# A change to a kernel

A Trainium2 kernel in raw Bass. Each change is traced through the code before it is run; then its result is given, and at the end why.

## The inputs

From the reference program:

~~~python
kernel_name = 'mk_gnn_preln_d1_gnn_r8_87a6ae'
_drawn_inputs = setup_inputs
def setup_inputs(seed: int=0):
    np.random.seed(seed)
    _w = jnp.asarray
    def _rec_inputs():
        import jax
        import jax.numpy as jnp
        _gk = jax.random.key(seed)
        x = -0.0005121 + 1.001 * jax.random.normal(jax.random.fold_in(_gk, 1), (6250, 64), jnp.float32)
        src = jax.random.randint(jax.random.fold_in(_gk, 2), (200000,), 0, 6250, jnp.int32)
        dst = jax.random.randint(jax.random.fold_in(_gk, 3), (200000,), 0, 6250, jnp.int32)
        _o = jnp.argsort(dst, stable=True)
        src = src[_o]
        dst = dst[_o]
        edge_attr_64 = -7.08334e-05 + 0.999895 * jax.random.normal(jax.random.fold_in(_gk, 11), (200000, 64), jnp.float32)
        return (x, src, dst, edge_attr_64)
    x, src, dst, edge_attr_64 = _rec_inputs()
    def _L0_gnn_setup():
        import jax, jax.numpy as jnp
        import numpy as np
        N_BONDS = 6250
        N_EDGES = 75000
        BOND_DIM = 64
        SPH_DIM = 64
        UNITS = 64
        key = jax.random.key(seed)
        k1, k2, k3, k4, k5 = jax.random.split(key, 5)
        bond_features = jax.random.normal(k1, (N_BONDS, BOND_DIM), dtype=jnp.float32)
        edges_sph_features = jax.random.normal(k2, (N_EDGES, SPH_DIM), dtype=jnp.float32)
        seg = jnp.sort(jax.random.randint(k3, (N_EDGES,), 0, N_BONDS, dtype=jnp.int32))
        nbr = jax.random.randint(k4, (N_EDGES,), 0, N_BONDS, dtype=jnp.int32)
        edges_neighbor = jnp.stack([seg, nbr], axis=1)
        kernel = jax.random.normal(k5, (BOND_DIM + SPH_DIM, UNITS), dtype=jnp.float32) * 0.05
        bias = jnp.zeros((UNITS,), dtype=jnp.float32)
        return {'bond_features': bond_features, 'edges_sph_features': edges_sph_features, 'edges_neighbor': edges_neighbor, 'kernel': kernel, 'bias': bias}
    _L0_gnn_all = _L0_gnn_setup()
    _L0_gnn_in = {k: v for k, v in _L0_gnn_all.items() if k in ('kernel', 'bias')}
    del _L0_gnn_all
    return {'x': x, 'src': src, 'dst': dst, 'edge_attr_64': edge_attr_64, 'L0_gnn_kernel': _L0_gnn_in['kernel'], 'L0_gnn_bias': _L0_gnn_in['bias']}
def setup_inputs(seed=0):
    import zlib
    import numpy as np
    out = dict(_drawn_inputs(seed))
    spreads = {'L0_gnn_bias': (0.0, 0.426)}
    factors = {}
    for name, (base, spread) in spreads.items():
        noise = np.random.default_rng([zlib.crc32(name.encode()), seed]).standard_normal(out[name].shape)
        drawn = base * np.exp(spread * noise) if base else spread * noise
        out[name] = jnp.asarray(drawn.astype(out[name].dtype))
    for name, factor in factors.items():
        out[name] = (out[name] * factor).astype(out[name].dtype)
    return out
~~~

## The kernel

This version passes the check below. Parts that the changes do not touch are left out, as marked.

~~~python
import concourse.bass as bass
from concourse import mybir
from contextlib import ExitStack
N_NODES, N_EDGES, F, P = 6250, 200000, 64, 128
BLOCKS = -(-N_NODES // P)
LAST = N_NODES - (P - 1) * BLOCKS
PARTS = ((0, LAST), (LAST, BLOCKS))
WIDE = 112
HW_ROWS = P * BLOCKS
PAIR = 2 * F
PAIRS = -(-BLOCKS // 2)
GROUP = 512 // PAIR
GROUPS = -(-PAIRS // GROUP)
STORE_AT = 5
CHUNK_J = 8
CHUNK = CHUNK_J * P
CHUNKS = N_EDGES // CHUNK
# ... lines 18 to 50 stand in the diff
HALF = NODES // 2
COLS = 2 * P
UNIT_GROUPS = ((0, 8), (8, 16), (16, UNITS))
GROUPS_2 = len(UNIT_GROUPS)
# ... lines 55 to 80 stand in the diff
            return ctx.enter_context(nc.sbuf_tensor(name, shape, dt))
        def sem(name):
            return ctx.enter_context(nc.semaphore(name))
# ... lines 84 to 89 stand in the diff
        span_no = sb("span_no", [P, 1], fp32)
        iota_row = sb("iota_row", [P, ROWS, 2], bf16)
        iota_bucket = sb("iota_bucket", [P, BUCKETS, CHUNK_J], bf16)
        iota_slot = sb("iota_slot", [P, SLOTS, 2], bf16)
        iota_node = sb("iota_node", [P, COLS, 2], bf16)
# ... lines 95 to 109 stand in the diff
        tab_bucket = sb("tab_bucket", [P, CHUNKS + 1, CHUNK_J], bf16)
        tab_key = sb("tab_key", [P, CHUNKS + 1, CHUNK_J], bf16)
# ... lines 112 to 123 stand in the diff
        cover = sb("cover", [P, 3], fp32)
        fit = sb("fit", [1, BUCKETS + 1], fp32)
        bad = sb("bad", [1, 1], i32)
        attr_in = [sb(f"attr_in{b}", [P, CHUNK_J, F], fp32) for b in range(2)]
# ... lines 128 to 134 stand in the diff
        xb = xpart[0:HALF, :].rearrange("p (i h f) -> p i h f", h=2, f=F)
        stage = sb("stage", [P, W_HW3], fp32)
        ht = stage[:, 0:PAIRS * P].rearrange("p (t c) -> p t c", c=P)
        guess = stage[:, 0:W_TAB]
# ... lines 139 to 142 left out
        row_out = [[stage[:, rows_at + (b * QS + q) * ROW_W // 2:rows_at + (b * QS + q + 1) * ROW_W // 2].bitcast(bf16)
# ... lines 144 to 148 left out
        turn_parts = sb("turn_parts", [P, W_LN], fp32)
        hw = turn_parts[:, :].rearrange("p (b f) -> p b f", f=F)
        ln_sq = hw
        in_parts = [turn_parts[:, b * W_PARTS:(b + 1) * W_PARTS] for b in range(2)]
# ... lines 153 to 161 stand in the diff
        dst_chunk = shared[:, 2 * CHUNK:4 * CHUNK].bitcast(i32).rearrange("p (g e) -> p g e", e=CHUNK)
        chunk_f = shared[:, 4 * CHUNK:8 * CHUNK].rearrange("p (q g e) -> p q g e", q=2, e=CHUNK)
# ... lines 164 to 170 stand in the diff
        hot_at = 2 * W_YIN
        node_hot = [shared[:, hot_at + sum(W_HOT[:g]):hot_at + sum(W_HOT[:g + 1])].bitcast(bf16).rearrange(
            "p (n m d) -> p n m d", m=COLS, d=2) for g in range(GROUPS_2)]
        keys = [sb(f"keys{b}", [P, UNITS // 2, EACH, 2], bf16) for b in range(2)]
# ... lines 175 to 184 left out
        f_src, f_move, f_dup = (shared[:, f_at + i * CHUNK_J:f_at + (i + 1) * CHUNK_J] for i in range(3))
        f_to_dst, f_to_src = (shared[:, f_at + (3 + i) * CHUNK_J:f_at + (4 + i) * CHUNK_J].bitcast(i32)
                              for i in range(2))
        ps = ctx.enter_context(nc.psum_tensor("ps", [P, 8, 512], fp32))
# ... lines 189 to 195 stand in the diff
        ps_dest = ps[:, 2, 400:400 + QS]
        ps_rank = ps[:, 3, 0:BUCKETS * CHUNK_J].rearrange("p (b j) -> p b j", j=CHUNK_J)
# ... lines 198 to 204 stand in the diff
        hw_dram = nc.dram_tensor("hw_dram", [HW_ROWS, HML], bf16, kind="Internal").ap()
        rel_dram = nc.dram_tensor("rel_dram", [TURNS, 2, 2, QS * P], bf16, kind="Internal").ap()
        acc = nc.dram_tensor("acc", [N_NODES + P, F], fp32, kind="Internal").ap()
# ... lines 208 to 210 left out
        pads_clear = sem("pads_clear")
# ... lines 212 to 214 left out
        zeroed = sem("zeroed")
# ... lines 216 to 233 left out
        first_ready = sem("first_ready")
# ... lines 235 to 238 left out
        src_used = sem("src_used")
# ... lines 240 to 244 left out
        bounds_laid = sem("bounds_laid")
        steps_laid = sem("steps_laid")
        bounds_turned = sem("bounds_turned")
        steps_turned = sem("steps_turned")
        bounds_kept = sem("bounds_kept")
# ... lines 250 to 275 left out
        pick_ready = sem("pick_ready")
# ... lines 277 to 280 left out
        row_kept = sem("row_kept")
# ... lines 282 to 358 left out
        def further(eng, before, body, after=None):
# ... lines 360 to 372 left out
        def _(sp):
            sp.wait_ge(rest_clear, 2)
            for rows, arr, landed in ((src_chunk, src, src_in), (dst_chunk, dst, dst_in)):
                at = (TURNS - 1) * 2 * CHUNK
# ... lines 377 to 394 left out
            def load_run(turn, b):
                c = turn * 2 + b
                base = sp.value_load(base_row[0:1, bass.ds(c, 1)], min_val=0, max_val=N_NODES - SPAN)
# ... lines 398 to 411 left out
            for i in range(BUCKETS):
                at = REGION0 + i * STRIDE + FEWEST
# ... lines 414 to 421 left out
            at = STORE_AT * GROUP * 2
# ... lines 423 to 443 left out
            def load_bucket(i, b, r):
                at = i * STRIDE + REGION0
# ... lines 446 to 476 left out
            def give():
                sp.wait_ge(f_added, F_ALL * (CHUNKS + 1))
                sp.dma_start(out, acc[0:N_NODES, :]).then_inc(f_copied, 16)
# ... lines 480 to 482 left out
        def _(pool):
            pos = dict(allow_small_or_imprecise_dtypes=True)
# ... lines 485 to 487 left out
            nc.gpsimd.memset(w_h2[:, :], 0.0).then_inc(w_clear, 1)
            nc.gpsimd.memset(ident[:, :], 0.0)
# ... lines 490 to 495 stand in the diff
            nc.gpsimd.memset(mask2[:, :, :], 1.0)
            for b in range(2):
                nc.gpsimd.memset(run_in[b][:, :, :], 0.0)
            nc.gpsimd.memset(ones[:, :], 1.0).then_inc(consts, 1)
            pool.wait_ge(consts, 1)
            nc.gpsimd.affine_select(out=ident[:, :], in_=ident[:, :], pattern=[[-1, P]], base=0,
                                    channel_multiplier=1, compare_op=ALU.not_equal, fill=1.0)
            nc.gpsimd.affine_select(out=ident_b[:, :], in_=ident_b[:, :], pattern=[[-1, P]], base=0,
                                    channel_multiplier=1, compare_op=ALU.not_equal, fill=1.0)
            nc.gpsimd.affine_select(out=sooner[:, :], in_=sooner[:, :], pattern=[[1, P]], base=0,
                                    channel_multiplier=-1, compare_op=ALU.is_gt, fill=0.0)
            nc.gpsimd.affine_select(out=sooner_f[:, :], in_=sooner_f[:, :], pattern=[[1, TURNS]], base=0,
                                    channel_multiplier=-1, compare_op=ALU.is_gt, fill=0.0)
# ... lines 509 to 529 stand in the diff
            nc.gpsimd.iota(iota_node[:, :, :], pattern=[[1, 2], [2, P], [0, 2]], base=0, channel_multiplier=0,
                           **pos).then_inc(nodes_known, 1)
            pool.wait_ge(base_first, 1)
            pool.wait_ge(dst_ready, 1)
            for g in range(2):
                nc.gpsimd.tensor_tensor(
                    rel_t[:, g, :].rearrange("t (h q p) -> t h q p", h=2, q=QS),
# ... lines 537 to 551 stand in the diff
            def scatter(turn, b, n, odd):
                c = turn * 2 + b
                pool.wait_ge(row_ready, c + 1)
                for q in range(QS):
                    pool.wait_ge(row_kept, QS * c + q + 1)
                    until(pool, added[b][q], 16 * turn)
                    pool.nop(nofuse=True)
                    nc.gpsimd.indirect_dma_start(
                        out=bins[:, :],
                        out_offset=bass.IndirectOffsetOnAxis(ap=to_row[odd][b][0:SENT, q:q + 1], axis=0),
                        in_=row_out[b][q][0:SENT, :], in_offset=None).then_inc(added[b][q], 16)
            chunks(pool, scatter)
            def add_further(c, n):
                pool.wait_ge(f_idx, c + 1)
                pool.nop(nofuse=True)
                for j in range(CHUNK_J):
                    nc.gpsimd.indirect_dma_start(
                        out=f_hw3[0:n, j, :], out_offset=None, in_=hw_dram,
                        in_offset=bass.IndirectOffsetOnAxis(ap=f_to_dst[0:n, j:j + 1], axis=0)).then_inc(f_rows, 16)
# ... lines 571 to 574 left out
                for j in range(CHUNK_J):
                    until(pool, f_added, F_ALL * c + 16 * j)
                    pool.nop(nofuse=True)
                    nc.gpsimd.indirect_dma_start(
                        out=acc[:, :], out_offset=bass.IndirectOffsetOnAxis(ap=f_to_src[0:n, j:j + 1], axis=0),
                        in_=f_y[0:n, j, :], in_offset=None, compute_op=ALU.add).then_inc(f_added, 16)
            further(pool, None, add_further)
        @block.scalar
        def _(act):
# ... lines 584 to 592 left out
            act.dma_start(bias_b[:, :], bias.rearrange("(a f) -> a f", a=1).broadcast_to([P, F])).then_inc(bias_in, 16)
            act.wait_ge(src_in, 64)
            nc.scalar.copy(chunk_f[0:TURNS, 0, 0, :], src_chunk[0:TURNS, 0, :]).then_inc(src_ready[0], 1)
# ... lines 596 to 606 left out
            def keep_hw(g):
                b0, b1 = g * GROUP * 2, min((g + 1) * GROUP * 2, BLOCKS)
                act.wait_ge(hw_ready, g + 1)
                nc.scalar.copy(hw[:, b0:b1, :].rearrange("p b f -> p (b f)"),
                               ps[:, 6 + g % 2, 0:(b1 - b0) * F]).then_inc(hw_kept, 1)
            for g in range(GROUPS):
# ... lines 613 to 615 left out
                nc.scalar.copy(ht[0:rows, g * GROUP:g * GROUP + n, :].rearrange("p t c -> p (t c)"),
                               ps[0:rows, g % 2, 0:n * P]).then_inc(ht_kept, 1)
# ... lines 618 to 620 left out
            at = STORE_AT * GROUP * 2
            act.wait_ge(hw_kept, GROUPS)
            act.wait_ge(rel_stored, 16)
            for b0, b1 in ((0, at), (at, BLOCKS)):
                nc.scalar.copy(hw3[:, b0:b1, 0:F], hw[:, b0:b1, :]).then_inc(hw_high, 1)
            for i, (b0, b1) in enumerate(((0, at), (at, BLOCKS))):
                act.wait_ge(hw_rest, i + 1)
# ... lines 628 to 646 stand in the diff
                until(act, y_ready, c - 1)
                nc.scalar.copy(zt[b], ps_t).then_inc(t_kept, 1)
            def keep_y(turn, b, odd):
# ... lines 650 to 652 left out
                nc.scalar.copy(parts[b][:, 0, :, 0:F], ps_y.rearrange("p q (h f) -> p (q h) f", h=2)).then_inc(y_kept, 1)
# ... lines 654 to 656 left out
            def keep(turn, b, n, odd):
                c = turn * 2 + b
                with_next(turn, b, odd, keep_y)
                with_second(turn, b, odd, keep_t)
                for q in range(QS):
# ... lines 662 to 670 stand in the diff
            keep_y(0, 0, 0)
            chunks(act, keep)
# ... lines 673 to 680 left out
            def keep_further(c, n):
                act.wait_ge(f_turned_ready, c + 1)
                nc.scalar.copy(f_turned[:, :, 0:n], turned_place(2)[0:F, :, 0:n]).then_inc(f_turned_kept, 1)
                act.wait_ge(f_summed, c + 1)
                nc.scalar.copy(f_y[0:n, :, :], ps[0:n, 7, :].rearrange("p (j f) -> p j f", f=F)).then_inc(f_kept, 1)
            further(act, None, keep_further)
        @block.vector
        def _(vec):
            links = [0]
            def link(ins):
                links[0] += 1
                ins.then_inc(dve, 1)
                vec.wait_ge(dve, links[0])
# ... lines 694 to 699 left out
            for b0, b1 in PARTS:
                nc.vector.tensor_tensor(ln[:, b0:b1, :], xres[:, b0:b1, :],
                                        ln_m[:, b0:b1].unsqueeze(2).broadcast_to([P, b1 - b0, F]),
                                        ALU.subtract).then_inc(ln_centred, 1)
# ... lines 704 to 722 left out
            for i in range(len(B_PIECES) - 1):
# ... lines 724 to 732 left out
                if i < len(PARTS):
# ... lines 734 to 736 left out
                    nc.vector.scalar_tensor_tensor(ln[:, b0:b1, :], ln[:, b0:b1, :], 0.0,
                                                   ln_rstd[:, b0:b1].unsqueeze(2).broadcast_to([P, b1 - b0, F]),
                                                   ALU.max, ALU.mult).then_inc(h_ready, 1)
            nc.vector.scalar_tensor_tensor(flat[2], flat[1], -float(NODES), flat[0], ALU.mult, ALU.add
                                           ).then_inc(src_used, 1)
# ... lines 742 to 748 left out
            at = STORE_AT * GROUP * 2
            for i, (b0, b1) in enumerate(((0, at), (at, BLOCKS))):
                vec.wait_ge(hw_high, i + 1)
                nc.vector.tensor_tensor(ln[:, b0:b1, :], hw[:, b0:b1, :], hw3[:, b0:b1, 0:F],
                                        ALU.subtract).then_inc(hw_rest, 1)
            for i, (b0, b1) in enumerate(((0, at), (at, BLOCKS))):
                vec.wait_ge(hw_mid, i + 1)
                nc.vector.tensor_tensor(hw3[:, b0:b1, 2 * F:HML], ln[:, b0:b1, :], hw3[:, b0:b1, F:2 * F],
                                        ALU.subtract).then_inc(hw_low, 1)
# ... lines 758 to 772 left out
            first = first_row[:, :, 0:BUCKETS]
            nc.vector.tensor_tensor(rows2, sums2, rows2, ALU.subtract)
# ... lines 775 to 810 stand in the diff
                c = turn * 2 + b
                vec.wait_ge(rel_landed[b], 32 * (turn + 1))
                until(vec, y_ready, c - 1)
                nc.vector.tensor_scalar(span_t[b], rel_in[b], span_no[:, 0:1], None, ALU.is_equal).then_inc(span_ready, 1)
# ... lines 815 to 823 stand in the diff
                vec.wait_ge(rank_ready, c + 1)
                nc.vector.tensor_tensor(hits[:, :, :], ps_rank,
                                        hot[:, bass.ds(c, 1), :, :].rearrange("p c b j -> p (c b) j"),
                                        ALU.mult).then_inc(hits_ready, 1)
                vec.wait_ge(y_kept, c + 1)
                nc.vector.tensor_tensor(parts[b][:, 1, :, 0:F], parts[b][:, 0, :, 0:F], upper[b][:, 0, :, 0:F],
                                        ALU.subtract).then_inc(rest_ready, 1)
# ... lines 831 to 836 left out
                nc.vector.tensor_tensor(upper[b][:, 2, :, 0:F], parts[b][:, 1, :, 0:F], upper[b][:, 1, :, 0:F],
                                        ALU.subtract).then_inc(low_ready, 1)
# ... lines 839 to 856 stand in the diff
                with_next(turn, b, odd, prepare)
                with_second(turn, b, odd, compare_rows)
            def add_bias():
                vec.wait_ge(bias_in, 16)
                vec.wait_ge(xb_in, 32)
                link(nc.vector.tensor_tensor(xb.rearrange("p i h f -> p (i h) f"), xb.rearrange("p i h f -> p (i h) f"),
                                             bias_b[0:HALF, :].unsqueeze(1).broadcast_to([HALF, 2 * BUCKETS, F]),
# ... lines 864 to 870 stand in the diff
            prepare(0, 0, 0)
# ... lines 872 to 880 left out
            nc.vector.tensor_reduce(cover[:, 2:3], cover[:, 0:2], AX.X, ALU.add).then_inc(covered, 1)
            vec.wait_ge(cover_total, 1)
            nc.vector.tensor_scalar(bad[0:1, 0:1], ps_cover, fit[:, BUCKETS:BUCKETS + 1], N_EDGES + BUCKETS - 0.5,
                                    ALU.add, ALU.is_lt).then_inc(bad_ready, 1)
# ... lines 885 to 893 left out
            def hot_bucket(i, b, r):
                for g, (u0, u1) in enumerate(UNIT_GROUPS):
# ... lines 896 to 898 left out
                    nc.vector.tensor_tensor(node_hot[g],
# ... lines 900 to 903 left out
                                            ALU.is_equal).then_inc(n_hot_ready, 1)
# ... lines 905 to 914 left out
            def compare_further(c, n):
                until(vec, f_added, F_ALL * c)
                at = bass.ds(c, 1)
# ... lines 918 to 934 left out
                nc.vector.tensor_reduce(f_dup[0:n, :], f_earlier[0:n, :, 0:n], AX.X, ALU.add).then_inc(f_dup_ready, 1)
                vec.wait_ge(f_dup_ready, c + 1)
                vec.wait_ge(f_move_ready, c + 1)
                nc.vector.scalar_tensor_tensor(f_dup[0:n, :], f_dup[0:n, :], 1.0, f_move[0:n, :], ALU.min,
                                               ALU.mult).then_inc(f_away, 1)
                vec.wait_ge(f_away, c + 1)
                nc.vector.tensor_tensor(f_to_src[0:n, :], f_dup[0:n, :], f_src[0:n, :], ALU.add).then_inc(f_to, 1)
                vec.wait_ge(f_rows, F_ALL * (c + 1))
                nc.vector.tensor_tensor(f_hw[0:n, :, :], f_hw3[0:n, :, 0:F], f_hw3[0:n, :, F:2 * F],
                                        ALU.add).then_inc(f_joined, 1)
                vec.wait_ge(f_joined, 2 * c + 1)
                nc.vector.tensor_tensor(f_hw[0:n, :, :], f_hw[0:n, :, :], f_hw3[0:n, :, 2 * F:HML],
                                        ALU.add).then_inc(f_joined, 1)
# ... lines 948 to 954 left out
        def _(pe):
# ... lines 956 to 970 left out
            for g in range(2):
                last = nc.tensor.matmul(ps_base[:, g, :], base_f[0:TURNS, g:g + 1].broadcast_to([TURNS, P]),
                                        ident[0:TURNS, 0:TURNS], start=True, stop=True)
            last.then_inc(base_turned, 1)
# ... lines 975 to 983 stand in the diff
                for t in range(g * GROUP, min((g + 1) * GROUP, PAIRS)):
# ... lines 985 to 1009 left out
            count(2)
# ... lines 1011 to 1020 stand in the diff
                until(pe, hits_ready, c)
# ... lines 1022 to 1027 stand in the diff
                c = turn * 2 + b
                pe.wait_ge(near_ready, c + 1)
                until(pe, row_ready, c)
# ... lines 1031 to 1039 stand in the diff
            def turn_attr(turn, b, odd):
                c = turn * 2 + b
# ... lines 1042 to 1050 left out
            def multiply(turn, b, q):
# ... lines 1052 to 1058 left out
                at = ps_y[:, q, :].rearrange("p (h f) -> p h f", h=2)
# ... lines 1060 to 1065 left out
            def pack(turn, b, n, q):
                c = turn * 2 + b
# ... lines 1068 to 1082 stand in the diff
                with_second(turn, b, odd, turn_attr)
                with_next(turn, b, odd, rank)
                with_next(turn, b, odd, find_rows)
                for q in range(QS):
                    pack(turn, b, n, q)
                    if q > 0:
# ... lines 1089 to 1106 stand in the diff
            for b in range(2):
                for q in range(QS):
# ... lines 1109 to 1112 left out
            nc.tensor.matmul(ps_cover, cover[:, 2:3], ones[:, :], start=True, stop=True).then_inc(cover_total, 1)
# ... lines 1114 to 1170 left out
~~~

## The check

Each version is built for the chip and then run in the instruction-level simulator with its race detector on. The run must end, and the outputs must be finite and agree with the reference within bounds. A version can fail by a data race, a semaphore race, a deadlock, NaN or inf, wrong values, a read of memory that it has not written, or a refusal by the build. The simulator fills memory that was never written with NaN and refuses most reads of bytes that still belong to an earlier tile. The race detector takes semaphore waits and drains, with what follows from them, as order. Queue order serves between TensorE's matmuls and transposes, except in the row-tile case below; on another engine it does not order a compute instruction's write after an earlier compute instruction's read, whatever the distance. It also counts as data races, when nothing orders them, two engines on one PSUM bank and 32-partition quadrant, reads included; two matmuls from different row tiles of one tiling mode into one bank and quadrant; and two Pool instructions in which different Q7 cores both read or both write the same 16 partitions, the cores being counted from each operand's start partition. A wait on an engine's compute instruction covers its earlier compute instructions. Most reads of SBUF or PSUM bytes last written under another tensor's name are refused, padding included.

## Change 1, to the kernel above

~~~diff
--- before.py
+++ after.py
@@ -18,33 +18,30 @@
 REST = N_EDGES - CHUNKS * CHUNK
 REST_P = REST // CHUNK_J
 TURNS = (CHUNKS + 1) // 2
-TILES = 2 * CHUNK_J
 SPAN = 63
 HML = 3 * F
 BUCKETS, NODES = 25, 250
 EACH = 3
-ROWS = (P + BUCKETS * (EACH - 1)) // EACH
+ROWS = (2 * P + BUCKETS * (EACH - 1)) // EACH
 SLOTS = EACH * ROWS
+SLOT0 = -P
 SIDE = P // 2
 QS = CHUNK_J // 2
-BOTH = 2 * ROWS
-SENT = 120
-IDLE_ROWS = 16
+TWOS = 2 * QS
+SENT = 7 * P // 8
 EDGE_W = F + 1
 PARTS_W = 3 * EDGE_W
 ROW_USED = EACH * PARTS_W
 ROW_W = ROW_USED + 3
 IDS = BUCKETS + 1
-ID_PAD = 32
 NEVER = 1000.0
-UNITS = 26
+UNITS = 24
 CAP = UNITS * P
 ZONE_U = 3
 FEWEST = CAP - ZONE_U * P
-MOST_IN_TILE = -(-P // EACH)
-assert SENT - BOTH <= IDLE_ROWS
-STRIDE = CAP + (TILES + 1) * MOST_IN_TILE
-REGION0 = TILES * SIDE + 2 * QS * IDLE_ROWS
+MOST_IN_TWO = -(-2 * P // EACH)
+STRIDE = CAP + (TWOS + 1) * MOST_IN_TWO
+REGION0 = TWOS * P
 BIN_ROWS = REGION0 + BUCKETS * STRIDE
 ZERO_BY = 2
 MAGIC = 1.5 * 2.0 ** 23
@@ -55,26 +52,26 @@
 B_PIECES = (0, 30, 58, 80, 92, TURNS)
 W_B = (CHUNKS + 1) * BUCKETS * CHUNK_J // 2
 W_LN = BLOCKS * F
-W_TMP = TILES * BUCKETS
+W_TMP = TWOS * BUCKETS
 W_YIN = UNITS * ROW_W // 2
 W_HOT = [(u1 - u0) * EACH * COLS // 2 for u0, u1 in UNIT_GROUPS]
-W_ALL = 2 * W_YIN + sum(W_HOT)
 W_TAB = (CHUNKS + 1) * CHUNK_J
 W_ZT = QS * P
 W_ROWS = QS * ROW_W // 2
 W_SPAN = QS * P // 2
 W_HW3 = BLOCKS * HML // 2
-W_PICK = 2 * (QS // 2) * EACH * BOTH * 2 // 2
+W_ALL = max(2 * W_YIN + sum(W_HOT), W_B + W_LN + 6 * W_TMP)
+W_PICK = CHUNK_J * SLOTS // 2
 W_PARTS = 3 * CHUNK_J * EDGE_W
-BOUND_TABLES, STEP_TABLES = 4 * QS, 2 * QS
+TABLES = 2 * QS
 def gnn_kernel(nc, x, src, dst, attr, kern, bias, out):
     fp32, bf16, i32 = mybir.dt.float32, mybir.dt.bfloat16, mybir.dt.int32
     ALU, ACT, AX = mybir.AluOpType, mybir.ActivationFunctionType, mybir.AxisListType
     assert CHUNKS % 2 == 1 and REST_P * CHUNK_J == REST and REST_P < P
-    assert BUCKETS * NODES == N_NODES and ROWS <= SIDE and W_B + W_LN + 6 * W_TMP <= W_ALL
+    assert BUCKETS * NODES == N_NODES and ROWS <= SENT
     assert 2 * W_ZT + 2 * W_ROWS + 4 * W_SPAN <= W_HW3 and PAIRS * P + CHUNK <= W_HW3
-    assert W_TAB + ZONE_U * ROW_W // 2 <= 2 * W_PICK and (BOUND_TABLES + STEP_TABLES) * P <= W_LN
-    assert ZERO_BY * 2 * CHUNK_J * MOST_IN_TILE <= FEWEST
+    assert 2 * TABLES * P <= W_LN
+    assert ZERO_BY * TWOS * MOST_IN_TWO <= FEWEST
     ctx = ExitStack()
     with ctx:
         def sb(name, shape, dt):
@@ -84,6 +81,7 @@
         ident = sb("ident", [P, P], fp32)
         ident_b = sb("ident_b", [P, P], bf16)
         sooner = sb("sooner", [P, P], bf16)
+        ones_b = sb("ones_b", [P, P], bf16)
         sooner_f = sb("sooner_f", [TURNS, TURNS], fp32)
         slide = sb("slide", [P, 2 * TURNS], bf16)
         ones = sb("ones", [P, 1], fp32)
@@ -95,15 +93,15 @@
         row_no = sb("row_no", [P, 2], fp32)
         spare_row = sb("spare_row", [P, 1], fp32)
         before = sb("before", [P, P], bf16)
-        mask2 = sb("mask2", [TURNS, BUCKETS, TILES], fp32)
+        mask2 = sb("mask2", [TURNS, BUCKETS, TWOS], fp32)
         region = sb("region", [TURNS, BUCKETS], fp32)
-        beyond = sb("beyond", [TURNS, TILES], fp32)
+        beyond = sb("beyond", [TURNS, TWOS], fp32)
         w_attr = sb("w_attr", [P, P], fp32)
         w_h2 = sb("w_h2", [PAIR, PAIR], fp32)
         bias_b = sb("bias_b", [P, F], fp32)
-        picks = sb("picks", [P, 2 * W_PICK], fp32)
+        picks = sb("picks", [P, max(2 * W_PICK, W_TAB + ZONE_U * ROW_W // 2)], fp32)
         pick = [picks[:, b * W_PICK:(b + 1) * W_PICK].bitcast(bf16).rearrange(
-            "p (h a k r d) -> p h a k r d", h=2, a=QS // 2, k=EACH, d=2) for b in range(2)]
+            "p (x s d) -> p x s d", x=QS, d=2) for b in range(2)]
         tab_src = picks[:, 0:W_TAB].rearrange("p (c j) -> p c j", j=CHUNK_J)
         zeros = picks[:, W_TAB:W_TAB + ZONE_U * ROW_W // 2].bitcast(bf16)
         tab_rel = sb("tab_rel", [P, CHUNKS + 1, CHUNK_J], fp32)
@@ -112,12 +110,12 @@
         base_b = sb("base_b", [P, CHUNKS + 1], fp32)
         base_row = sb("base_row", [1, CHUNKS + 1], i32)
         base_f = sb("base_f", [P, 2], fp32)
-        first_row = sb("first_row", [TURNS, TILES, IDS], fp32)
-        step_high = sb("step_high", [TURNS, TILES, IDS], bf16)
-        t_bound = sb("t_bound", [P, TURNS, BOUND_TABLES], bf16)
-        t_step = sb("t_step", [P, TURNS, STEP_TABLES], bf16)
+        first_row = sb("first_row", [TURNS, TWOS, IDS], fp32)
+        step_high = sb("step_high", [TURNS, TWOS, IDS], bf16)
+        t_bound = sb("t_bound", [P, TURNS, TABLES], bf16)
+        t_step = sb("t_step", [P, TURNS, TABLES], bf16)
         first3 = sb("first3", [TURNS, 2, BUCKETS, CHUNK_J], bf16)
-        to_dest = sb("to_dest", [TURNS, TILES, IDS], fp32)
+        to_dest = sb("to_dest", [TURNS, TWOS, IDS], fp32)
         ln_m = sb("ln_m", [P, BLOCKS], fp32)
         ln_var = sb("ln_var", [P, BLOCKS], fp32)
         ln_rstd = sb("ln_rstd", [P, BLOCKS], fp32)
@@ -128,7 +126,7 @@
         run_in = [sb(f"run_in{b}", [P, 2, HML], bf16) for b in range(2)]
         hits = sb("hits", [P, BUCKETS, CHUNK_J], bf16)
         place = sb("place", [P, 2, QS // 2, 2], bf16)
-        near = [sb(f"near{b}", [P, 4, ROWS, 2], bf16) for b in range(2)]
+        near = [sb(f"near{b}", [P, QS // 2, ROWS, 2], bf16) for b in range(2)]
         to_row = [[sb(f"to_row{odd}_{b}", [P, QS], i32) for b in range(2)] for odd in range(2)]
         xpart = sb("xpart", [P, BUCKETS * 2 * F], fp32)
         xres = xpart[:, 0:BLOCKS * F].rearrange("p (b f) -> p b f", f=F)
@@ -153,9 +151,9 @@
         parts = [t.rearrange("p (m j w) -> p m j w", m=3, j=CHUNK_J) for t in in_parts]
         upper = [t.bitcast(bf16).rearrange("p (m j w d) -> p m j w d", m=3, j=CHUNK_J, d=2)[:, :, :, :, 1]
                  for t in in_parts]
-        tables = turn_parts[0:TURNS, 0:(BOUND_TABLES + STEP_TABLES) * P].rearrange("g (n i) -> g n i", i=P)
-        s_bound = tables[:, 0:BOUND_TABLES, :]
-        s_step = tables[:, BOUND_TABLES:BOUND_TABLES + STEP_TABLES, :]
+        tables = turn_parts[0:TURNS, 0:2 * TABLES * P].rearrange("g (n i) -> g n i", i=P)
+        s_bound = tables[:, 0:TABLES, :]
+        s_step = tables[:, TABLES:2 * TABLES, :]
         shared = sb("shared", [P, W_ALL], fp32)
         hot = shared[:, 0:W_B].bitcast(bf16).rearrange("p (c b j) -> p c b j", b=BUCKETS, j=CHUNK_J)
         src_chunk = shared[:, 0:2 * CHUNK].bitcast(i32).rearrange("p (g e) -> p g e", e=CHUNK)
@@ -164,7 +162,7 @@
         ln = shared[:, W_B:W_B + W_LN].rearrange("p (b f) -> p b f", f=F)
         tmp = [shared[0:TURNS, W_B + W_LN + i * W_TMP:W_B + W_LN + (i + 1) * W_TMP] for i in range(6)]
         counted = tmp[0]
-        rows2, sums2 = (t.rearrange("g (b t) -> g b t", t=TILES) for t in tmp[1:3])
+        rows2, sums2 = (t.rearrange("g (b t) -> g b t", t=TWOS) for t in tmp[1:3])
         rows1, sums1, mask1 = (t.rearrange("g (t b) -> g t b", b=BUCKETS) for t in tmp[3:6])
         yin = [shared[:, b * W_YIN:(b + 1) * W_YIN].bitcast(bf16).rearrange("p (u c) -> p u c", c=ROW_W)
                for b in range(2)]
@@ -189,7 +187,7 @@
         def turned_place(i):
             return ps[:, 2 * i:2 * i + 2, :].rearrange("p a (b c) -> p (a b) c", c=P)
         ps_base = ps[:, 2, 0:2 * TURNS].rearrange("p (g t) -> p g t", g=2)
-        ps_count = ps[0:TURNS, 3, 0:TILES * BUCKETS]
+        ps_count = ps[0:TURNS, 3, 0:TWOS * BUCKETS]
         ps_before = ps[0:TURNS, 2, 256:256 + BUCKETS]
         ps_total = ps[0:1, 2, 320:320 + BUCKETS]
         ps_cover = ps[0:1, 2, 384:385]
@@ -198,7 +196,7 @@
         ps_rows = [ps[:, 4 * i:4 * i + 2, :].rearrange("p a (k c) -> p (a k) c", k=2) for i in range(2)]
         ps_t = ps[:, 6, :].rearrange("p (q e) -> p q e", e=P)
         ps_y = ps[:, 7, :].rearrange("p (q e) -> p q e", e=P)
-        ps_bound = [ps[:, 4 * i:4 * i + 2, 0:4 * TURNS].rearrange("p a (n t) -> p a n t", t=TURNS) for i in range(2)]
+        ps_bound = ps[:, 0:2, 0:4 * TURNS].rearrange("p a (n t) -> p a n t", t=TURNS)
         ps_step = ps[:, 6:8, 0:4 * TURNS].rearrange("p a (n t) -> p a n t", t=TURNS)
         ps_sum = [ps[:, 2 * b:2 * b + 2, 0:HML] for b in range(2)]
         bins = nc.dram_tensor("bins", [BIN_ROWS, ROW_W], bf16, kind="Internal").ap()
@@ -490,6 +488,7 @@
             nc.gpsimd.memset(ident_b[:, :], 0.0)
             nc.gpsimd.memset(sooner[:, :], 1.0)
             nc.gpsimd.memset(before[:, :], 1.0)
+            nc.gpsimd.memset(ones_b[:, :], 1.0)
             nc.gpsimd.memset(sooner_f[:, :], 1.0)
             nc.gpsimd.memset(slide[:, :], 0.0)
             nc.gpsimd.memset(mask1[:, :, :], 1.0)
@@ -509,21 +508,20 @@
             nc.gpsimd.memset(slide[:, TURNS - 1:TURNS], 1.0)
             nc.gpsimd.memset(mask1[:, :, 0:1], 0.0)
             nc.gpsimd.memset(mask2[:, :, 0:1], 0.0)
-            nc.gpsimd.iota(to_dest[:, :, BUCKETS:IDS], pattern=[[SIDE, TILES]], base=0, channel_multiplier=0, **pos)
+            nc.gpsimd.iota(to_dest[:, :, BUCKETS:IDS], pattern=[[P, TWOS]], base=0, channel_multiplier=0, **pos)
             nc.gpsimd.iota(iota_bucket[:, :, :], pattern=[[1, BUCKETS], [0, CHUNK_J]], base=0, channel_multiplier=0,
                            **pos)
             nc.gpsimd.iota(region[:, :], pattern=[[STRIDE, BUCKETS]], base=REGION0, channel_multiplier=0, **pos)
-            nc.gpsimd.iota(beyond[:, :], pattern=[[MOST_IN_TILE, TILES]], base=MOST_IN_TILE, channel_multiplier=0, **pos)
+            nc.gpsimd.iota(beyond[:, :], pattern=[[MOST_IN_TWO, TWOS]], base=MOST_IN_TWO, channel_multiplier=0, **pos)
             nc.gpsimd.iota(row_no[:, :], pattern=[[0, 2]], base=0, channel_multiplier=1, **pos).then_inc(consts, 1)
             nc.gpsimd.affine_select(out=before[:, :], in_=before[:, :], pattern=[[-1, P]], base=0,
                                     channel_multiplier=1, compare_op=ALU.is_gt, fill=0.0)
             nc.gpsimd.iota(spare_row[:, :], pattern=[[1, 1]], base=N_NODES, channel_multiplier=1, **pos)
-            nc.gpsimd.iota(iota_slot[:, :, :], pattern=[[1, EACH], [EACH, ROWS], [0, 2]], base=0,
+            nc.gpsimd.iota(iota_slot[:, :, :], pattern=[[1, EACH], [EACH, ROWS], [0, 2]], base=SLOT0,
                            channel_multiplier=0, **pos).then_inc(consts, 1)
             for odd in range(2):
                 for b in range(2):
-                    nc.gpsimd.iota(to_row[odd][b][:, :], pattern=[[IDLE_ROWS, QS]],
-                                   base=TILES * SIDE + b * QS * IDLE_ROWS - BOTH, channel_multiplier=1)
+                    nc.gpsimd.iota(to_row[odd][b][:, :], pattern=[[P, QS]], base=b * QS * P, channel_multiplier=1)
             nc.gpsimd.memset(zeros, 0.0).then_inc(zero_ready, 1)
             nc.gpsimd.iota(iota_row[:, :, :], pattern=[[1, ROWS], [0, 2]], base=0, channel_multiplier=0, **pos
                            ).then_inc(rows_known, 1)
@@ -537,15 +535,12 @@
                     chunk_f[0:TURNS, 1, g, :].rearrange("t (p q h) -> t h q p", q=QS, h=2),
                     base_f[0:TURNS, g:g + 1].unsqueeze(2).unsqueeze(3).broadcast_to([TURNS, 2, QS, P]),
                     ALU.subtract).then_inc(rel_ready, 1)
-            pool.wait_ge(zeroed, 16 * BUCKETS)
-            pool.wait_ge(src_used, 1)
-            nc.gpsimd.memset(picks[:, :], 0.0).then_inc(pads_clear, 1)
             pool.wait_ge(hw_rest, 2)
             nc.gpsimd.memset(s_bound, NEVER).then_inc(tables_clear, 1)
             nc.gpsimd.memset(s_step, 0.0).then_inc(tables_clear, 1)
             pool.wait_ge(hw_stored, 32)
             nc.gpsimd.memset(rows_all, 0.0).then_inc(pads_clear, 1)
-            pool.wait_ge(bounds_turned, 2)
+            pool.wait_ge(bounds_turned, 1)
             pool.wait_ge(steps_turned, 1)
             for b in range(2):
                 nc.gpsimd.memset(parts[b][:, 1:3, :, F:EDGE_W], 0.0).then_inc(pads_clear, 1)
@@ -628,19 +623,12 @@
                 nc.scalar.copy(hw3[:, b0:b1, F:2 * F], ln[:, b0:b1, :]).then_inc(hw_mid, 1)
             act.wait_ge(first_known, 2)
             act.wait_ge(tables_clear, 2)
-            bound_to = s_bound.rearrange("g (x h d) i -> g x h d i", h=2, d=2)
-            tile_first = first_row[:, :, :].rearrange("g (x d h) i -> g x h d i", d=2, h=2)
-            for h in range(2):
-                for part in range(2):
-                    at = part * SIDE + h * ID_PAD
-                    nc.scalar.copy(bound_to[:, :, h, :, at:at + IDS], tile_first[:, :, h, :, :]).then_inc(bounds_laid, 1)
-            bound_kept = t_bound[:, :, :].rearrange("p t (i a n) -> p i a n t", i=2, a=2)
+            for part in range(2):
+                nc.scalar.copy(s_bound[:, :, part * SIDE:part * SIDE + IDS], first_row[:, :, :]).then_inc(bounds_laid, 1)
             act.wait_ge(bounds_turned, 1)
-            nc.scalar.copy(bound_kept[:, 0, :, :, :], ps_bound[0]).then_inc(bounds_kept, 1)
+            nc.scalar.copy(t_bound[:, :, :].rearrange("p t (a n) -> p a n t", a=2), ps_bound).then_inc(bounds_kept, 1)
             act.wait_ge(steps_turned, 1)
             nc.scalar.copy(t_step[:, :, :].rearrange("p t (a n) -> p a n t", a=2), ps_step).then_inc(steps_kept, 1)
-            act.wait_ge(bounds_turned, 2)
-            nc.scalar.copy(bound_kept[:, 1, :, :, :], ps_bound[1]).then_inc(bounds_kept, 1)
             def keep_t(turn, b, odd):
                 c = turn * 2 + b
                 act.wait_ge(t_ready, c + 1)
@@ -662,9 +650,9 @@
                     act.wait_ge(packed, QS * c + q + 1)
                     until(act, added[b][q], 16 * turn)
                     if isinstance(c, int) and c == 0 and q == 0:
-                        act.wait_ge(pads_clear, 2)
-                    nc.scalar.copy(row_out[b][q][0:BOTH, 0:ROW_USED].rearrange("p (k w) -> p k w", w=PARTS_W),
-                                   ps_rows[q % 2][0:BOTH, 0:EACH, 0:PARTS_W]).then_inc(row_kept, 1)
+                        act.wait_ge(pads_clear, 1)
+                    nc.scalar.copy(row_out[b][q][0:ROWS, 0:ROW_USED].rearrange("p (k w) -> p k w", w=PARTS_W),
+                                   ps_rows[q % 2][0:ROWS, 0:EACH, 0:PARTS_W]).then_inc(row_kept, 1)
             act.wait_ge(hw_stored, 32)
             keep_t(0, 0, 0)
             keep_t(0, 1, 0)
@@ -775,36 +763,32 @@
             nc.vector.tensor_tensor(first, sums1, rows1, ALU.subtract).then_inc(first_known, 1)
             nc.vector.tensor_copy(first_row[:, :, BUCKETS:IDS], sums1[:, :, BUCKETS - 1:BUCKETS]).then_inc(first_known, 1)
             vec.wait_ge(first_known, 1)
-            nc.vector.tensor_scalar(first3[:, :, :, :].rearrange("g c b j -> g c j b"),
-                                    first.rearrange("g (c j) b -> g c j b", c=2), float(EACH), None, ALU.mult
-                                    ).then_inc(first_ready, 1)
+            for c in range(2):
+                nc.vector.tensor_scalar(first3[:, c, :, :].rearrange("g b (q h) -> g q b h", h=2),
+                                        first[:, c * QS:(c + 1) * QS, :].unsqueeze(3).broadcast_to([TURNS, QS, BUCKETS, 2]),
+                                        float(EACH), float(SLOT0), ALU.mult, ALU.add).then_inc(first_ready, 1)
             vec.wait_ge(before_ready, 1)
-            link(nc.vector.tensor_tensor(rows2, rows2, ps_before.unsqueeze(2).broadcast_to([TURNS, BUCKETS, TILES]),
+            link(nc.vector.tensor_tensor(rows2, rows2, ps_before.unsqueeze(2).broadcast_to([TURNS, BUCKETS, TWOS]),
                                          ALU.add))
             link(nc.vector.scalar_tensor_tensor(sums2, rows2, float(CAP),
-                                                beyond[:, :].unsqueeze(1).broadcast_to([TURNS, BUCKETS, TILES]),
+                                                beyond[:, :].unsqueeze(1).broadcast_to([TURNS, BUCKETS, TWOS]),
                                                 ALU.is_gt, ALU.mult))
             link(nc.vector.scalar_tensor_tensor(rows2, rows2, float(CAP), sums2, ALU.min, ALU.add))
-            link(nc.vector.tensor_tensor(rows2, rows2, region[:, :].unsqueeze(2).broadcast_to([TURNS, BUCKETS, TILES]),
+            link(nc.vector.tensor_tensor(rows2, rows2, region[:, :].unsqueeze(2).broadcast_to([TURNS, BUCKETS, TWOS]),
                                          ALU.add))
             link(nc.vector.tensor_tensor(to_dest[:, :, 0:BUCKETS], rows2.rearrange("g b t -> g t b"), first,
                                          ALU.subtract))
-            step_f = shared[0:TURNS, W_B + W_LN + 3 * W_TMP:W_B + W_LN + 3 * W_TMP + TILES * IDS].rearrange(
+            step_f = shared[0:TURNS, W_B + W_LN + 3 * W_TMP:W_B + W_LN + 3 * W_TMP + TWOS * IDS].rearrange(
                 "g (t i) -> g t i", i=IDS)
             nc.vector.tensor_copy(step_f[:, :, 0:1], to_dest[:, :, 0:1])
             link(nc.vector.tensor_tensor(step_f[:, :, 1:IDS], to_dest[:, :, 1:IDS], to_dest[:, :, 0:BUCKETS],
                                          ALU.subtract))
             link(nc.vector.tensor_copy(step_high[:, :, :], step_f))
             vec.wait_ge(tables_clear, 2)
-            tile_step, tile_high = (t.rearrange("g (x h) i -> g x h i", h=2) for t in (step_f, step_high[:, :, :]))
-            for h in range(2):
-                at = h * ID_PAD
-                nc.vector.tensor_copy(s_step[:, :, at:at + IDS], tile_high[:, :, h, :]).then_inc(steps_laid, 1)
-                nc.vector.tensor_tensor(s_step[:, :, SIDE + at:SIDE + at + IDS], tile_step[:, :, h, :],
-                                        tile_high[:, :, h, :], ALU.subtract).then_inc(steps_laid, 1)
-            nc.vector.tensor_scalar(fit[:, 0:BUCKETS], ps_total, float(FEWEST), float(CAP), ALU.max, ALU.min)
-            link(nc.vector.tensor_scalar(row_no[:, 1:2], row_no[:, 0:1], ROWS - 0.5, -float(ROWS), ALU.is_gt, ALU.mult))
-            link(nc.vector.tensor_tensor(row_no[:, 0:1], row_no[:, 0:1], row_no[:, 1:2], ALU.add))
+            nc.vector.tensor_copy(s_step[:, :, 0:IDS], step_high[:, :, :]).then_inc(steps_laid, 1)
+            nc.vector.tensor_tensor(s_step[:, :, SIDE:SIDE + IDS], step_f, step_high[:, :, :], ALU.subtract
+                                    ).then_inc(steps_laid, 1)
+            link(nc.vector.tensor_scalar(fit[:, 0:BUCKETS], ps_total, float(FEWEST), float(CAP), ALU.max, ALU.min))
             link(nc.vector.tensor_tensor(fit[:, 0:BUCKETS], fit[:, 0:BUCKETS], ps_total, ALU.is_equal))
             nc.vector.tensor_reduce(fit[:, BUCKETS:BUCKETS + 1], fit[:, 0:BUCKETS], AX.X, ALU.add)
             def spread(turn, b, odd):
@@ -815,9 +799,9 @@
             def compare_rows(turn, b, odd):
                 c = turn * 2 + b
                 until(vec, dest_ready, c - 1)
-                bound = t_bound[:, bass.ds(turn, 1), b * 8:(b + 1) * 8].rearrange("p t (x d) -> p (t x) d", d=2)
-                nc.vector.tensor_tensor(near[b][:, :, :, :], bound.unsqueeze(2).broadcast_to([P, 4, ROWS, 2]),
-                                        iota_row[:, :, :].unsqueeze(1).broadcast_to([P, 4, ROWS, 2]),
+                bound = t_bound[:, bass.ds(turn, 1), b * QS:(b + 1) * QS].rearrange("p t (a d) -> p (t a) d", d=2)
+                nc.vector.tensor_tensor(near[b][:, :, :, :], bound.unsqueeze(2).broadcast_to([P, QS // 2, ROWS, 2]),
+                                        iota_row[:, :, :].unsqueeze(1).broadcast_to([P, QS // 2, ROWS, 2]),
                                         ALU.is_le).then_inc(near_ready, 1)
             def prepare(turn, b, odd):
                 c = turn * 2 + b
@@ -839,18 +823,15 @@
                 vec.wait_ge(place_ready, c + 1)
                 until(vec, packed, QS * (c - 1))
                 if isinstance(c, int) and c == 0:
-                    vec.wait_ge(pads_clear, 1)
-                for h in range(2):
-                    for a in range(QS // 2):
-                        nc.vector.tensor_tensor(
-                            pick[b][:, h, a, :, h * ROWS:(h + 1) * ROWS, :],
-                            iota_slot[:, :, :].rearrange("p (k r) d -> p k r d", k=EACH),
-                            place[:, h, a, :].unsqueeze(1).unsqueeze(1).broadcast_to([P, EACH, ROWS, 2]),
-                            ALU.is_equal).then_inc(pick_ready, 1)
+                    vec.wait_ge(zeroed, 16 * BUCKETS)
+                    vec.wait_ge(src_used, 1)
+                nc.vector.tensor_tensor(pick[b], iota_slot[:, :, :].unsqueeze(1).broadcast_to([P, QS, SLOTS, 2]),
+                                        place[:, :, :, :].rearrange("p h a d -> p (h a) d").unsqueeze(2).broadcast_to(
+                                            [P, QS, SLOTS, 2]), ALU.is_equal).then_inc(pick_ready, 1)
                 vec.wait_ge(dest_ready, c + 1)
                 for q in range(QS):
                     until(vec, added[b][q], 16 * (turn - 1))
-                nc.vector.tensor_scalar(to_row[odd][b][0:BOTH, :], ps_dest[0:BOTH, :], row_no[0:BOTH, 0:1],
+                nc.vector.tensor_scalar(to_row[odd][b][0:ROWS, :], ps_dest[0:ROWS, :], row_no[0:ROWS, 0:1],
                                         None, ALU.add).then_inc(row_ready, 1)
             def prepare_later(turn, b, n, odd):
                 with_second(turn, b, odd, spread)
@@ -864,7 +845,7 @@
                                              ALU.add))
             vec.wait_ge(consts, 3)
             vec.wait_ge(rows_known, 1)
-            vec.wait_ge(bounds_kept, 2)
+            vec.wait_ge(bounds_kept, 1)
             compare_rows(0, 0, 0)
             spread(0, 0, 0)
             spread(0, 1, 0)
@@ -975,9 +956,12 @@
             def count(i):
                 pe.wait_ge(hot_ready, i + 1)
                 for t in range(B_PIECES[i], B_PIECES[i + 1]):
-                    last = nc.tensor.matmul(ps_count, slide[:, TURNS - 1 - t:2 * TURNS - 1 - t],
-                                            hot[:, 2 * t:2 * t + 2, :, :].rearrange("p c b j -> p (c b j)"),
-                                            start=t == 0, stop=t == TURNS - 1)
+                    for h in range(2):
+                        last = nc.tensor.matmul(ps_count.rearrange("g (x q) -> g x q", q=QS),
+                                                slide[:, TURNS - 1 - t:2 * TURNS - 1 - t],
+                                                hot[:, 2 * t:2 * t + 2, :, :].rearrange("p c b (q h) -> p (c b) q h", h=2
+                                                                                        )[:, :, :, h],
+                                                start=t == 0 and h == 0, stop=t == TURNS - 1 and h == 1)
                 return last
             def turn_h(g):
                 until(pe, ht_kept, g - 1)
@@ -1011,10 +995,10 @@
             count(3)
             count(4).then_inc(counts_ready, 1)
             pe.wait_ge(sums_ready, 1)
-            nc.tensor.matmul(ps_before, sooner_f[:, :], sums2[:, :, TILES - 1], start=True, stop=True)
-            nc.tensor.matmul(ps_total, ones[0:TURNS, :], sums2[:, :, TILES - 1], start=True, stop=True
+            nc.tensor.matmul(ps_before, sooner_f[:, :], sums2[:, :, TWOS - 1], start=True, stop=True)
+            nc.tensor.matmul(ps_total, ones[0:TURNS, :], sums2[:, :, TWOS - 1], start=True, stop=True
                              ).then_inc(before_ready, 1)
-            pe.wait_ge(first_ready, 1)
+            pe.wait_ge(first_ready, 2)
             pe.wait_ge(hw_kept, GROUPS)
             def rank(turn, b, odd):
                 c = turn * 2 + b
@@ -1022,6 +1006,9 @@
                 pe.nop(nofuse=True)
                 nc.tensor.matmul(ps_rank, sooner[:, :], hot[:, bass.ds(c, 1), :, :].rearrange("p c b j -> p (c b) j"),
                                  start=True, stop=False)
+                by_pair = hot[:, bass.ds(c, 1), :, :].rearrange("p c b (q h) -> p (c b) q h", h=2)
+                nc.tensor.matmul(ps_rank.rearrange("p b (q h) -> p b q h", h=2)[:, :, :, 1], ones_b[:, :],
+                                 by_pair[:, :, :, 0], start=False, stop=False)
                 nc.tensor.matmul(ps_rank, ident_b[0:TURNS, bass.ds(turn, 1)].broadcast_to([TURNS, P]),
                                  first3[:, b, :, :], start=False, stop=True).then_inc(rank_ready, 1)
             def find_rows(turn, b, odd):
@@ -1031,9 +1018,8 @@
                 if isinstance(c, int) and c == 0:
                     pe.wait_ge(steps_kept, 1)
                 pe.nop(nofuse=True)
-                at_or_over = near[b][:, :, :, :].rearrange("p (a h) r d -> p a (h r) d", h=2)
                 for q in range(QS):
-                    last = nc.tensor.matmul(ps_dest[0:BOTH, q:q + 1], at_or_over[:, q // 2, :, q % 2],
+                    last = nc.tensor.matmul(ps_dest[0:ROWS, q:q + 1], near[b][:, q // 2, :, q % 2],
                                             t_step[:, bass.ds(turn, 1), b * QS + q:b * QS + q + 1].rearrange(
                                                 "p t i -> p (t i)"), start=True, stop=True)
                 last.then_inc(dest_ready, 1)
@@ -1068,15 +1054,16 @@
                 if q == 0:
                     pe.wait_ge(low_ready, c + 1)
                     pe.wait_ge(key_ready, c + 1)
-                    pe.wait_ge(pick_ready, QS * (c + 1))
+                    pe.wait_ge(pick_ready, c + 1)
                     if isinstance(c, int) and c == 0:
-                        pe.wait_ge(pads_clear, 4)
-                        pe.wait_ge(bounds_kept, 2)
+                        pe.wait_ge(pads_clear, 3)
+                        pe.wait_ge(bounds_kept, 1)
                 until(pe, row_kept, QS * c + q - 1)
                 pe.nop(nofuse=True)
                 for k in range(EACH):
                     for h in range(2):
-                        last = nc.tensor.matmul(ps_rows[q % 2][0:BOTH, k, 0:PARTS_W], pick[b][0:n, h, q // 2, k, :, q % 2],
+                        last = nc.tensor.matmul(ps_rows[q % 2][0:ROWS, k, 0:PARTS_W],
+                                                pick[b][0:n, h * 2 + q // 2, k * ROWS:(k + 1) * ROWS, q % 2],
                                                 upper[b][0:n, :, 2 * q + h, :], start=h == 0, stop=h == 1)
                 last.then_inc(packed, 1)
             def chunk(turn, b, n, odd):
@@ -1089,18 +1076,14 @@
                         with_second(turn, b, odd, lambda t, c, o: multiply(t, c, q - 1))
                 with_second(turn, b, odd, lambda t, c, o: multiply(t, c, QS - 1))
             rank(0, 0, 0)
-            for i in range(2):
-                if i == 0:
-                    pe.wait_ge(bounds_laid, 4)
-                for n in range(8):
-                    last = nc.tensor.transpose(ps_bound[i][:, n // 4, n % 4, :], s_bound[:, i * 8 + n, :],
-                                               ident[0:TURNS, 0:TURNS])
-                last.then_inc(bounds_turned, 1)
-                if i == 0:
-                    pe.wait_ge(steps_laid, 4)
-                    for n in range(8):
-                        last = nc.tensor.transpose(ps_step[:, n // 4, n % 4, :], s_step[:, n, :], ident[0:TURNS, 0:TURNS])
-                    last.then_inc(steps_turned, 1)
+            pe.wait_ge(bounds_laid, 2)
+            for n in range(TABLES):
+                last = nc.tensor.transpose(ps_bound[:, n // 4, n % 4, :], s_bound[:, n, :], ident[0:TURNS, 0:TURNS])
+            last.then_inc(bounds_turned, 1)
+            pe.wait_ge(steps_laid, 2)
+            for n in range(TABLES):
+                last = nc.tensor.transpose(ps_step[:, n // 4, n % 4, :], s_step[:, n, :], ident[0:TURNS, 0:TURNS])
+            last.then_inc(steps_turned, 1)
             turn_attr(0, 0, 0)
             pe.wait_ge(w_in, 64)
             turn_attr(0, 1, 0)
~~~

### Trace

1. Hunks in order.
- Constants: ROWS=(256+50)//3=102, SLOTS=306, SLOT0=-128, TWOS=8, SENT=112, UNITS=24, CAP=3072, FEWEST=2688, MOST_IN_TWO=86, STRIDE=3846, REGION0=1024.
- Widths and asserts: W_TMP=200, W_PICK=1224, TABLES=8, new W_ALL.
- Buffers: new `ones_b`; `picks`, `first_row`, `t_bound`, `near`, `tables` resized.
- PSUM: `ps_count` 200 columns; `ps_bound` only banks 0-1.
- Pool: `ones_b` memset, iota bases, `picks` memset and its two waits removed.
- ACT: bounds laid in two copies, one kept copy, `pads_clear` 1, rows 0:102.
- Vector: `first3` in two ops, steps laid in two ops, `row_no` fold removed, one `pick` op.
- PE: count with h, extra rank matmul, find_rows and pack at 102 rows, 8+8 transposes.

2. Asserts and widths. W_B=19600, W_LN=3136, 6*200=1200, total 23936. W_YIN=24*588/2=7056 and W_HOT=3*3072, so 14112+9216=23328. W_ALL=23936. 2*8*128=2048<=3136. 1024+2352+1024=4400<=4704. 2*8*86=1376<=2688. All hold. `picks` is max(2448, 1568+882=2450)=2450, wide enough for `zeros`. `pick` is 2448 bf16 = 4*306*2. Larger items (`ones_b` 256 B, `iota_slot` about 500 B) are small beside `shared`, which falls from 25272 to 23936 words.

3. Does the bucket capacity hold for the data? A pair of tiles has 256 edges, about 10.24 per bucket, so (10.24+1)/3=3.75 rows. Over 780 pairs plus four short ones this is about 2928 rows. The spread is about 88/3=29, near 31 with rounding. 3072 is over four spreads above, 2688 far below. The zeroed rows 2688..3071 cover the unused tail, so stage two reads no unwritten row. The overflow start CAP+8*86 plus 86 rows is CAP+9*86=STRIDE-REGION-relative end. Fits.

4. Count. `hot[:, 2t:2t+2]` becomes [P,50,4] for each h. c stride 200 and b stride 8 merge. The output (x q) has 200 columns. start only at t=0,h=0, stop at t=97,h=1, and each matmul covers all columns, so every pass adds. The consumer of `counted` is left out; its layout is still c, b, j with j now 4.

5. Rank. j=2q+h. Matmul 1 covers all 200 columns with start. Matmul 2 writes [P,25,4] at odd j, adding the whole h=0 column through `ones_b`; its bits were set by matmul 1, so it adds. Matmul 3 adds 3*first-128. Is `ones_b` written in time? Its memset precedes the `ones` memset that increments `consts`, and `sooner`, already needed by PE, is finished only after `pool.wait_ge(consts, 1)`. Closed. Do padding rows of the last chunk (n=40) matter now? `ones_b` sums all 128 partitions of `hot`; the count matmul already sums all 128, so nonzero pads would have spoiled the counts before. Closed.

6. `first3`: output "g b (q h) -> g q b h" is [98,4,25,2]; input broadcast is the same. Two increments, and `pe.wait_ge(first_ready, 2)`. Values run -128..175, exact in bf16, like `iota_slot` (-128+3r+k, top 177). Could an edge with no bucket fall on value 0, now a middle slot? Previously value 0 was slot 0, equally live, so every real edge has a bucket (src lies in 0..6249 = 25*250). Closed.

7. Pick and pack. `place` (h a) flattens to h*2+a, and PE reads `h * 2 + q // 2` and `q % 2`, i.e. h,a,d. Slot k*102+r holds 3r+k-128, so output k, row r matches. M=102, output 195 columns inside 256-column places. The two h matmuls accumulate before the next k starts.
`pick_ready` is one per chunk, wait c+1. The write into buffer b waits `packed` QS*(c-1), covering chunk c-2.
Does writing `place` for c+1 race with the pick read of c? The printed lines leave the reduce out, but it needs `hits`, whose completion wait covers all earlier Vector instructions, the pick of c included.

8. Removed Pool block. `picks` was cleared after `zeroed` and `src_used`. Now every one of 4*306*2 elements is written by `pick`, so no padding is read. Vector at c=0 waits `zeroed` 400 and `src_used` 1 before overwriting `zeros` and `tab_src`. Does scatter still follow the zeroing of `bins`? Pool waits `row_ready` c+1, incremented after Vector's `zeroed` wait. Ordered. No cycle arises: Vector earlier waited `tables_clear`, which used to stand behind `zeroed`.
`pads_clear` is now rows 1, parts 2 and 3. ACT waits 1, PE waits 3. Both match.

9. Tables. `s_bound` [98,8,128] takes ids at 0:26 and 64:90; `bounds_laid` reaches 2, PE waits 2. `s_step` takes high at 0:26 and rest at 64:90; `steps_laid` reaches 2. Steps up to about 97174 have a bf16 spacing of 512, so the rest is at most 256 and exact. Bounds up to 102 and NEVER=1000 are exact. `step_f` uses 208 words from tmp[3], inside 600 words left. It overlaps `sums1`, whose read by the `first_row` copy precedes several `link` waits on Vector. Closed.

10. Transposes: 8 to banks 0-1 and 8 to banks 6-7, each 4*98=392 columns. `bounds_turned` 1, `bounds_kept` 1, and every printed waiter (ACT, Pool, Vector, PE) asks 1. Pool clears `parts` over the tables only after `bounds_turned` 1 and `steps_turned` 1. `turn_attr`'s body is left out; before the change, too, no printed wait stood between the step transposes and it, so its bank order is untouched. Shape of the kept copy: [P,2,4,98] on both sides.

11. find_rows. `near` [P,2,102,2], bound slice b*4:(b+1)*4 as (a d); PE takes q//2, q%2 and `t_step` b*4+q. `ps_dest[0:102]` plus `row_no` (partition number) gives the row. The removed fold served only the second half. `row_no` is covered by Vector's `consts` 3 wait. `near` reuse waits `dest_ready` c-1, the find_rows of c-2.

12. Destinations. Used rows go to region rows. Idle rows below 102 go to 128t+p from `to_dest`; partitions 102..111 keep the iota b*512+q*128+p=128t+p. Unique within a DMA, and under 1024. Does a later turn rewrite the same idle rows unordered? Same b and q wait `added[b][q]` at 16*turn first. Closed. Partitions 102..111 of `row_out` hold zeros from `rows_all`. UNITS=24 keeps UNIT_GROUPS even, (16,24).

13. Weighing: no fault found in printed lines. The riskiest new access is the pick write over `zeros` and `tab_src`, closed by `vec.wait_ge(zeroed, 16 * BUCKETS)` and `vec.wait_ge(src_used, 1)`. The remaining risk is in left-out lines, such as the reader of `counted` or another waiter on the lowered counts. The forecast is a pass.

Verdict before the run: it passes the check (chance of passing: 86 in 100).

### Result

The version passed the check. It also gave the right result on a Trainium2 chip.

## Why change 1 passed

A near version failed with a data race:

~~~text
RaceCondition: Single-core race (core 0)
READ(fit) without proper synchronization with prior op WRITE(fit) which is DVE instruction #57, but this READ is only synchronized with DVE instructions through #54.
Prior Instruction I-1746 : DVE TensorScalarPtr out=[dt.float32@fit_set:[[26, 1], [1, 25]]] in=[dt.float32@ps_set+1344:[[4096, 1], [1, 25]], 2688, 3072] op0=AluOpType.max reverse0=False op1=AluOpType.min reverse1=False apply_transpose=False is_tensor_scalar_addr=False is_scalar_tensor_tensor=False is_tensor_tensor_scan=False negate_second_output=False 
[cut]
~~~

From that version to this one:

~~~diff
--- before.py
+++ after.py
@@ -789,5 +789,5 @@
             nc.vector.tensor_tensor(s_step[:, :, SIDE:SIDE + IDS], step_f, step_high[:, :, :], ALU.subtract
                                     ).then_inc(steps_laid, 1)
-            nc.vector.tensor_scalar(fit[:, 0:BUCKETS], ps_total, float(FEWEST), float(CAP), ALU.max, ALU.min)
+            link(nc.vector.tensor_scalar(fit[:, 0:BUCKETS], ps_total, float(FEWEST), float(CAP), ALU.max, ALU.min))
             link(nc.vector.tensor_tensor(fit[:, 0:BUCKETS], fit[:, 0:BUCKETS], ps_total, ALU.is_equal))
             nc.vector.tensor_reduce(fit[:, BUCKETS:BUCKETS + 1], fit[:, 0:BUCKETS], AX.X, ALU.add)
~~~

The place most easily broken is the chain on `fit`. `link(...)` increments `dve` and then waits for it, and a wait on an engine's compute instruction covers its earlier compute instructions.

In the version before the change, the clamp of `ps_total` into `fit[:, 0:BUCKETS]` carried no `link`. The two linked `row_no` fold operations stood between it and the `ALU.is_equal` operation that reads `fit`, and their waits covered the clamp too. A row's number is now its partition number, so the fold goes, and its waits go with it. The change therefore puts `link(...)` on the clamp itself.

The near version differs only in lacking that `link`. Its message names the max/min write of `fit` with 2688 and 3072 (`FEWEST`, `CAP`) as DVE #57 and says the read is synchronized only through #54. That matches the order of the code: the last linked operation is the `step_high` copy, then come the two `s_step` writes, then the clamp.

The deciding rule, that Vector queue order alone does not cover a write followed by a read, comes from the message. The Trainium skill's page on VectorE agrees: it reports stale same-engine reads on trn2 without a semaphore. The near version on a chip: not run.

The trace in hindsight. No step reached this edge. Step 13 rested on the `pick` write over `zeros` and `tab_src`, a real risk that its two waits close. Step 1 lists "`row_no` fold removed" but not the `link` added to the clamp.

Step 11 is false in "The removed fold served only the second half": its two `link` waits also ordered the `fit` clamp before its reader.

Among the sums that recount correctly are 23936 words of `shared`, 2450 of `picks` and a stride of 3846. Step 4 (reader of `counted`), step 7 (the reduce into `place`) and step 10 (body of `turn_attr`) leaned on left-out lines; the pass settles these for the checker, and the chip run gave the right result.

To carry over. When a change removes linked Vector operations, check which earlier unlinked write their waits also covered, and whether its later Vector reader still has a semaphore wait behind that write.
